# A change to a kernel

A Trainium2 kernel in raw Bass. Each change is traced through the code before it is run; then its result is given, and at the end why.

## The inputs

From the reference program:

~~~python
kernel_name = 'mk_adaln_ffn_d1_seqx_r4_f74301'
_drawn_inputs = setup_inputs
def setup_inputs(seed: int=0):
    np.random.seed(seed)
    _w = jnp.asarray
    def _rec_inputs():
        import jax
        import jax.numpy as jnp
        _rk = jax.random.key(seed)
        x = -1.394e-06 + 0.9999 * jax.random.normal(jax.random.fold_in(_rk, 1), (16, 256, 512), jnp.float32)
        _lenS = 256 - jax.random.randint(jax.random.fold_in(_rk, 7), (16,), 0, max(1, 256 // 4) + 1, jnp.int32)
        _lenS2 = 256 - jax.random.randint(jax.random.fold_in(_rk, 8), (16,), 0, max(1, 256 // 4) + 1, jnp.int32)
        cond_2048 = -0.00499425 + 1.0058 * jax.random.normal(jax.random.fold_in(_rk, 11), (16, 512), jnp.float32)
        return (x, cond_2048)
    x, cond_2048 = _rec_inputs()
    def _L0_cond_setup():
        import jax, jax.numpy as jnp
        import numpy as np
        B, T, D = (16, 128, 512)
        key = jax.random.key(seed)
        k0, k1, k2, k3 = jax.random.split(key, 4)
        scale = 1.0 / np.sqrt(D)
        return {'initial_state': jax.random.normal(k0, (B, D), jnp.float32), 'inputs': jax.random.normal(k1, (B, T, D), jnp.float32), 'W_ih': jax.random.normal(k2, (D, 3 * D), jnp.float32) * scale, 'W_hh': jax.random.normal(k3, (D, 3 * D), jnp.float32) * scale, 'b_ih': jnp.zeros((3 * D,), jnp.float32), 'b_hh': jnp.zeros((3 * D,), jnp.float32)}
    _L0_cond_all = _L0_cond_setup()
    _L0_cond_in = {k: v for k, v in _L0_cond_all.items() if k in ('W_ih', 'W_hh', 'b_ih', 'b_hh')}
    del _L0_cond_all
    def _L0_ffn_setup():
        import jax, jax.numpy as jnp
        import numpy as np
        IN_F, OUT_F = (512, 512)
        N_EXPERTS, RANK, TOP_K = (8, 128, 2)
        key = jax.random.key(seed)
        k_x, k_r, k_a, k_b = jax.random.split(key, 4)
        hidden_states = jax.random.normal(k_x, (4, 1024, IN_F), dtype=jnp.float32)
        router_w = jax.random.normal(k_r, (IN_F, N_EXPERTS), dtype=jnp.float32) * IN_F ** (-0.5)
        Wa = jax.random.normal(k_a, (N_EXPERTS, IN_F, RANK), dtype=jnp.float32) * IN_F ** (-0.5)
        Wb = jax.random.normal(k_b, (N_EXPERTS, RANK, OUT_F), dtype=jnp.float32) * RANK ** (-0.5)
        return {'hidden_states': hidden_states, 'router_w': router_w, 'Wa': Wa, 'Wb': Wb}
    _L0_ffn_all = _L0_ffn_setup()
    _L0_ffn_in = {k: v for k, v in _L0_ffn_all.items() if k in ('router_w', 'Wa', 'Wb')}
    del _L0_ffn_all
    return {'x': x, 'cond_2048': cond_2048, 'L0_cond_W_ih': _L0_cond_in['W_ih'], 'L0_cond_W_hh': _L0_cond_in['W_hh'], 'L0_cond_b_ih': _L0_cond_in['b_ih'], 'L0_cond_b_hh': _L0_cond_in['b_hh'], 'L0_ffn_router_w': _L0_ffn_in['router_w'], 'L0_ffn_Wa': _L0_ffn_in['Wa'], 'L0_ffn_Wb': _L0_ffn_in['Wb']}
def setup_inputs(seed=0):
    import zlib
    import numpy as np
    out = dict(_drawn_inputs(seed))
    spreads = {'L0_cond_b_ih': (0.0, 0.1), 'L0_cond_b_hh': (0.0, 0.1)}
    factors = {}
    for name, (base, spread) in spreads.items():
        noise = np.random.default_rng([zlib.crc32(name.encode()), seed]).standard_normal(out[name].shape)
        drawn = base * np.exp(spread * noise) if base else spread * noise
        out[name] = jnp.asarray(drawn.astype(out[name].dtype))
    for name, factor in factors.items():
        out[name] = (out[name] * factor).astype(out[name].dtype)
    return out
~~~

## The kernel

This version passes the check below. Parts that the changes do not touch are left out, as marked.

~~~python
from contextlib import ExitStack
import concourse.bass as bass
from concourse import mybir
F32 = mybir.dt.float32
F16 = mybir.dt.float16
U32 = mybir.dt.uint32
ALU = mybir.AluOpType
ACT = mybir.ActivationFunctionType
P = 128
PART_SCALE = 128.0
PROD_SCALE = PART_SCALE * PART_SCALE
TERMS = ((0, 0), (0, 1), (1, 0))
NORM_FLOOR = 1e-12
HN, RG, ZG = 0, 1, 2
def wait(eng, sem, value):
    if value > 0:
        eng.wait_ge(sem, value)
def gru_moe_kernel(nc, x, cond, W_ih, W_hh, b_ih, b_hh, router_w, Wa, Wb, out):
    B, T, D = x.shape
    NE, _, R = Wa.shape
    K = D // P
    S = P // B
    NB = T // S
    DOWN, UP, ADD = S + 4, S + 5, S + 5
    AHEAD = 3
    FIRST = 3
# ... lines 27 to 29 left out
    with ExitStack() as ctx:
        def sb(name, shape, dt=F32):
            return ctx.enter_context(nc.sbuf_tensor(name, shape, dt))
        def ps(name, shape):
            return ctx.enter_context(nc.psum_tensor(name, shape, F32))
        def sem(name):
            return ctx.enter_context(nc.semaphore(name))
# ... lines 37 to 46 left out
        win = sb("win", [P, 2, K, K, P], F16)
        wa = sb("wa", [P, 2, K, NE, R], F16)
        wb = sb("wb", [P, 2, NE, D], F16)
        rw = sb("rw", [P, 2, K, NE], F16)
        bias_h = sb("bias_h", [P, 3, P])
        bias_i = sb("bias_i", [P, 3, P])
        bias_s = sb("bias_s", [P, 3, P])
        bias_hi = sb("bias_hi", [P, 3, P], F16)
        bias_own = sb("bias_own", [P, 3, P], F16)
        bias_row = sb("bias_row", [P, 3, P], F16)
        scale_rows = sb("scale_rows", [P, K, 32], F16)
        low_row = sb("low_row", [P, 1])
        step_rows = sb("step_rows", [P, 2])
        bias_n = sb("bias_n", [P, 32])
        bias_n_turned = sb("bias_n_turned", [P, 32])
        bias_n_scaled = sb("bias_n_scaled", [P, K])
        ones = sb("ones", [P, 1])
# ... lines 64 to 68 left out
        XIN, XS = 5, 3
# ... lines 70 to 76 left out
        HB = 3
        st = sb("st", [P, K, 32], F16)
        hparts = sb("hparts", [P, HB, K, S, 32], F16)
# ... lines 80 to 105 left out
        y32 = sb("y32", [P, P])
# ... lines 107 to 109 left out
        gates = [ps(f"gates{i}", [P, 4 * P]) for i in range(2)]
        zbank = ps("zbank", [P, 4 * P])
        pairs = [ps(f"pairs{i}", [P, 4 * P]) for i in range(2)]
        nbank = ps("nbank", [P, 4 * P])
        ybank = ps("ybank", [P, 4 * P])
        obank = ps("obank", [P, 4 * P])
        LAST = T - DOWN
        last_y, last_o = [ybank, zbank], [obank] + pairs + gates
        first_banks = [obank, ybank, obank]
        def n_at(b, m):
            return (nbank, obank, zbank, nbank)[m] if b == 0 else nbank
        def y_at(m):
            return ybank if m < LAST else last_y[(m - LAST) % 2]
        def o_at(m):
            return obank if m < LAST else last_o[(m - LAST) % len(last_o)]
        consts_ready = sem("consts_ready")
        cond_loaded = sem("cond_loaded")
        bias_loaded = sem("bias_loaded")
        bias_step = sem("bias_step")
        whh_loaded = [sem(f"whh{k}_loaded") for k in range(K)]
        wih_loaded = [sem(f"wih{k}_loaded") for k in range(K)]
        wa_loaded, wb_loaded, rw_loaded = sem("wa_loaded"), sem("wb_loaded"), sem("rw_loaded")
        hi_split = sem("hi_split")
        win_hi_split = sem("win_hi_split")
        win_scaled = sem("win_scaled")
        win_split = sem("win_split")
# ... lines 136 to 147 left out
        seeded = sem("seeded")
        gi_done = sem("gi_done")
        gi_ready = sem("gi_ready")
        z_seeded = sem("z_seeded")
# ... lines 152 to 174 left out
        wt_ready = sem("wt_ready")
        comb_step = sem("comb_step")
        y_done = sem("y_done")
        yhi_ready = sem("yhi_ready")
        y32_ready = sem("y32_ready")
        ylo_ready = sem("ylo_ready")
        o_done = sem("o_done")
        acc_done = sem("acc_done")
        out_sent = sem("out_sent")
        N_CONST = 22
        SQ_STEPS, TOP_STEPS, RN_STEPS, COMB_STEPS = 2, 2, 2, 4
        SPLITS = []
        def split_ih(k):
            for g in range(2):
                src = wih32[:, k, g, :].rearrange("p (j c) -> p j c", j=K)
                parts = [wx[:, p, k, :, g * P:(g + 1) * P] for p in range(2)]
                SPLITS.append((wih_loaded[k], 16, src, parts[0], [(src, parts[0], parts[1])]))
# ... lines 192 to 196 left out
        def win_parts(k):
            rows = wih32[:, k, 2, :].rearrange("p (j m c) -> p j m c", m=K, c=32)
            return rows, [win[:, p, k, :, :].rearrange("p m (j c) -> p j m c", c=32) for p in range(2)]
        for k in range(K):
            split_ih(k)
        N_IH_SPLITS = len(SPLITS)
        for k in range(K):
            split_hh(k)
        N_GRU_SPLITS = len(SPLITS)
        def split_wb(e):
            src = wb32[:, e, :]
            SPLITS.append((wb_loaded, 16, src, wb[:, 0, e, :], [(src, wb[:, 0, e, :], wb[:, 1, e, :])]))
# ... lines 209 to 214 left out
        LATE = 2
        SPLITS.append((rw_loaded, 16 * K, rw32[:, :, :], rw[:, 0, :, :],
                       [(rw32[:, :, :], rw[:, 0, :, :], rw[:, 1, :, :])]))
        N_RW_SPLITS = len(SPLITS)
# ... lines 219 to 224 left out
                wa_split_at[NE // 2] = len(SPLITS)
            for e in range(half * NE // 2, (half + 1) * NE // 2):
                split_wb(e)
                wb_split_at[e] = len(SPLITS)
        def splits_before(n):
            return sum(len(SPLITS[i][4]) for i in range(n))
        X_AT = 6
        def past(n):
            return n // S % HB
        block = ctx.enter_context(nc.Block())
        @block.sync
        def _(sp):
            def load_x(b):
                wait(sp, acc_done, (b - XIN) * NE + 1)
                loaded = first_loaded[b] if b < FIRST else xin_loaded[b % 2]
                sp.dma_start(xin[:, b % XIN, :], x_blocks[b]).then_inc(loaded, 16)
            def turn_x(b):
                sp.wait_ge(xlo_ready, b + 1)
                wait(sp, pair_done, S // 2 * (b - XS + 1))
                wait(sp, gi_done, K * (b - XS + 1))
                for part in range(2):
                    sp.dma_start_transpose(xs[:, b % XS, part, :, :], xh[:, b % 2, part, :]).then_inc(x_turned[b % 2], 16)
            def store(f):
                sp.wait_ge(acc_done, (f + 1) * NE)
                sp.dma_start(out_blocks[f], outb[:, :]).then_inc(out_sent, 16)
            def load_hh(k):
                for j in range(K):
                    d0 = j * P + k * 32
                    sp.dma_start(whh32[32 * j:32 * j + 32, k, :, :, :].rearrange("p g j c -> p (g j c)"),
                                 W_hh[d0:d0 + 32, :]).then_inc(whh_loaded[k], 16)
            def load_wa(k):
                for j in range(K):
                    d0 = j * P + k * 32
                    sp.dma_start(wa32[k][32 * j:32 * j + 32, :, :],
                                 Wa[:, d0:d0 + 32, :].rearrange("e p r -> p e r")).then_inc(wa_loaded, 16)
            load_x(0)
            sp.wait_ge(consts_ready, 2)
            for j in range(K):
                sp.dma_start(cond_sb[32 * j:32 * j + B, :], cond[:, j * P:(j + 1) * P]).then_inc(cond_loaded, 16)
                for tile, vector in ((bias_h, b_hh), (bias_i, b_ih)):
                    sp.dma_start(tile[32 * j:32 * j + 2, :, :],
                                 vector.rearrange("(o g j c) -> j o g c", o=1, g=3, j=K)[j].broadcast_to([2, 3, P])
                                 ).then_inc(bias_loaded, 16)
                n0 = 2 * D + j * P
                sp.dma_start(bias_n[32 * j:32 * j + K, :], b_ih[n0:n0 + P].rearrange("(m c) -> m c", c=32)
                             ).then_inc(bias_loaded, 16)
            load_x(1)
            for k in range(K):
                load_hh(k)
            load_x(2)
            for k in range(K):
                sp.dma_start(rw32[:, k, :], router_w.rearrange("(j k c) e -> k j c e", j=K, k=K)[k]
                             ).then_inc(rw_loaded, 16)
            sp.wait_ge(weights_split, splits_before(N_IH_SPLITS))
            sp.wait_ge(win_split, K)
            sp.dma_start(wb32, Wb.rearrange("e r n -> r e n")).then_inc(wb_loaded, 16)
            load_wa(0)
            load_wa(1)
            load_x(3)
            sp.wait_ge(weights_split, splits_before(N_GRU_SPLITS))
            load_wa(2)
            load_wa(3)
            for i in range(NB + 2):
                if i >= 2:
                    store(i - 2)
                if i + 4 < NB:
                    load_x(i + 4)
                if i + 3 < NB:
                    turn_x(i + 3)
            sp.wait_ge(out_sent, 16 * NB)
        @block.gpsimd
        def _(pool):
# ... lines 297 to 327 left out
            def split_x(b, half, n):
                of = slice(half * D // 2, (half + 1) * D // 2)
                pool.wait_ge(xhi_ready, b + 1)
                pool.wait_ge(x_scaled, b - 2)
                pool.wait_ge(both_parts_ready, 2 * (n + 2))
                low = nc.gpsimd.tensor_tensor(xh[:, b % 2, 1, of], x128[:, of], xh[:, b % 2, 0, of], ALU.subtract)
                if half:
                    low.then_inc(xlo_ready, 1)
            def fold_squares(f, n):
                pool.wait_ge(sq_ready, f + 1)
                if n < T:
                    pool.wait_ge(both_parts_ready, 2 * (n + 2))
                nc.gpsimd.tensor_tensor(sq2[:, :], sq[:, 0:2 * P], sq[:, 2 * P:4 * P], ALU.add).then_inc(sq_step, 1)
            def add_squares(f, n):
                pool.wait_ge(sq_step, f * SQ_STEPS + 1)
                wait(pool, logits_done, f)
                if n < T:
                    pool.wait_ge(both_parts_ready, 2 * (n + 2))
                nc.gpsimd.tensor_tensor(sqs[:, :], sq2[:, 0:P], sq2[:, P:2 * P], ALU.add).then_inc(sq_step, 1)
            def low_y(m):
                pool.wait_ge(yhi_ready, m + 1)
                pool.wait_ge(y32_ready, m + 1)
                wait(pool, o_done, m - 1)
                nc.gpsimd.tensor_tensor(y[:, m % 2, 1, :], y32[:, :], y[:, m % 2, 0, :], ALU.subtract
                                        ).then_inc(ylo_ready, 1)
            def invert_norm(f):
                r0, most = f * RN_STEPS, NORM_FLOOR * PROD_SCALE
                pool.wait_ge(router_read, f + 1)
                nc.gpsimd.tensor_scalar(normf[:, :], router[:, NE:NE + 1], PROD_SCALE, most * most, ALU.mult, ALU.max
                                        ).then_inc(rnorm_step, 1)
                pool.wait_ge(rnorm_step, r0 + 1)
                wait(pool, wt_ready, f)
                nc.gpsimd.tensor_tensor(rnorm[:, :], normf[:, :], root_pow[:, :], ALU.pow).then_inc(rnorm_step, 1)
            def gaps(f):
                pool.wait_ge(top_step, f * TOP_STEPS + 1)
                wait(pool, wt_ready, f)
                nc.gpsimd.tensor_tensor(gap[:, 0:1], top[:, 0:1], top[:, 1:2], ALU.subtract).then_inc(gap_ready, 1)
                nc.gpsimd.tensor_tensor(gap[:, 1:2], top[:, 1:2], top[:, 0:1], ALU.subtract).then_inc(gap_ready, 1)
                pool.wait_ge(top_step, (f + 1) * TOP_STEPS)
                nc.gpsimd.tensor_copy(top_no[:, :], top_at[:, :]).then_inc(gap_ready, 1)
            def combine(f):
                c0 = f * COMB_STEPS
                pool.wait_ge(wt_ready, f + 1)
                nc.gpsimd.tensor_scalar(wts[:, :], wt[:, :], 1 / PROD_SCALE, None, ALU.mult).then_inc(comb_step, 1)
                pool.wait_ge(comb_step, c0 + 1)
                pool.wait_ge(gap_ready, 3 * (f + 1))
                for t in range(2):
                    nc.gpsimd.tensor_scalar(pick[:, t, :], expert_no[:, :], top_no[:, t:t + 1], wts[:, t:t + 1],
                                            ALU.is_equal, ALU.mult).then_inc(comb_step, 1)
                pool.wait_ge(comb_step, c0 + 3)
                wait(pool, acc_done, f * NE)
                nc.gpsimd.tensor_tensor(comb[:, :], pick[:, 0, :], pick[:, 1, :], ALU.add).then_inc(comb_step, 1)
            for k in range(K):
                split_win(k)
            def beside(n):
                i, s = n // S, n % S
                if s == 1 and 1 <= i:
                    fold_squares(i - 1, n)
                if s == 2 and 1 <= i:
                    add_squares(i - 1, n)
                if s == X_AT + 1 and i + 3 < NB:
                    split_x(i + 3, 0, n)
                if s == 0 and 1 <= i and i + 2 < NB:
                    split_x(i + 2, 1, n)
                if 0 <= n - DOWN:
                    low_y(n - DOWN)
                if s == 3 and 1 <= i:
                    invert_norm(i - 1)
                    gaps(i - 1)
                if s == 4 and 1 <= i:
                    combine(i - 1)
            def last_experts():
                fold_squares(NB - 1, T)
                add_squares(NB - 1, T)
                for m in range(LAST, T):
                    low_y(m)
                    if m == LAST + 3:
                        invert_norm(NB - 1)
                        gaps(NB - 1)
                    if m == LAST + 4:
                        combine(NB - 1)
            for n in range(T):
                beside(n)
            last_experts()
        @block.scalar
        def _(act):
            for k in range(K):
                act.dma_start(wih32[:, k, :, :].rearrange("p g n -> p (g n)"), W_ih[k * P:(k + 1) * P, :]
                              ).then_inc(wih_loaded[k], 16)
            def split_win(k):
                rows, (hi, _) = win_parts(k)
                act.wait_ge(wih_loaded[k], 16)
                nc.scalar.activation(hi, rows, ACT.Copy, scale=PART_SCALE).then_inc(win_hi_split, 1)
                wait(act, win_split, k)
                nc.scalar.activation(x128[:, :], wih32[:, k, 2, :], ACT.Copy, scale=PART_SCALE).then_inc(win_scaled, 1)
            def split_weights(n):
                loaded, count, src, hi, _ = SPLITS[n]
                act.wait_ge(loaded, count)
                nc.scalar.activation(hi, src, ACT.Copy, scale=PART_SCALE).then_inc(hi_split, 1)
            def split_first(b):
                act.wait_ge(first_turned, b + 1)
                nc.scalar.activation(xs[:, b, 0, :, :].rearrange("p k t -> p (k t)"), first_banks[b][:, :], ACT.Copy,
                                     scale=PART_SCALE).then_inc(xhi_ready, 1)
            def split_x(b):
                act.wait_ge(xin_loaded[b % 2], 16 * ((b - FIRST) // 2 + 1))
                wait(act, x_turned[b % 2], 32 * ((b - FIRST) // 2))
                nc.scalar.activation(xh[:, b % 2, 0, :], xin[:, b % XIN, :], ACT.Copy, scale=PART_SCALE
                                     ).then_inc(xhi_ready, 1)
            def scale_x(b):
                wait(act, xlo_ready, b)
                act.wait_ge(win_split, K)
                nc.scalar.activation(x128[:, :], xin[:, b % XIN, :], ACT.Copy, scale=PART_SCALE).then_inc(x_scaled, 1)
            def seed(n):
                q = n % 2
                act.wait_ge(pair_done, n // 2 + 1)
                wait(act, rh_turned, n - 1)
                nc.scalar.activation(gates[n % 2][:, 0:2 * P], pairs[n // 2 % 2][:, 0:2 * P], ACT.Copy,
                                     scale=step_rows[:, q:q + 1]).then_inc(seeded, 1)
            def seed_z(n):
                q = n % 2
                act.wait_ge(pair_done, n // 2 + 1)
                wait(act, z_turned, n)
                nc.scalar.activation(zbank[:, 0:P], pairs[n // 2 % 2][:, 2 * P:3 * P], ACT.Copy,
                                     scale=step_rows[:, q:q + 1]).then_inc(z_seeded, 1)
            def add_gi_bias(b, m):
                act.wait_ge(gi_done, K * b + m + 1)
                if b >= 2 and m == 1:
                    act.wait_ge(logits_done, b - 1)
                nc.scalar.activation(gi_n[:, b % 2, m, :], n_at(b, m)[:, 0:P], ACT.Identity,
                                     bias=bias_n_scaled[:, m:m + 1]).then_inc(gi_ready, 1)
            def copy_high(n):
                act.wait_ge(hhi_ready, n + 2)
                nc.scalar.activation(hparts[:, past(n), :, n % S, 0:B], st[:, :, 0:B], ACT.Copy
                                     ).then_inc(both_parts_ready, 1)
            def gru_step(n):
                act.wait_ge(rh_summed, n + 1)
                nc.scalar.activation(rr[:, :], pre[:, RG, :, :].rearrange("p k b -> p (k b)"), ACT.Sigmoid,
                                     scale=1 / PROD_SCALE).then_inc(r_ready, 1)
                act.wait_ge(z_summed, n + 1)
                zpre = pre[:, ZG, :, :].rearrange("p k b -> p (k b)")
                nc.scalar.activation(zz[:, :, :].rearrange("p k b -> p (k b)"), zpre, ACT.Sigmoid,
                                     scale=1 / PROD_SCALE).then_inc(z_ready, 1)
                nc.scalar.activation(omz[:, :], zpre, ACT.Sigmoid, scale=-1 / PROD_SCALE)
                act.wait_ge(npre_ready, n + 1)
                nc.scalar.activation(nn[:, :], npre[:, :, :].rearrange("p k b -> p (k b)"), ACT.Tanh,
                                     scale=1 / PROD_SCALE).then_inc(n_ready, 1)
                if n + 1 < T:
                    seed_z(n + 1)
            def square(f):
                wait(act, sq_step, (f - 1) * SQ_STEPS + 1)
                act.wait_ge(h_ready, (f + 1) * S + 1)
                nc.scalar.activation(sq[:, :], hist[:, f % HB, :, :, :].rearrange("p k s b -> p (k s b)"), ACT.Square
                                     ).then_inc(sq_ready, 1)
            def gather_states(f, part):
                act.wait_ge(both_parts_ready, 2 * ((f + 1) * S + 1))
                wait(act, logits_done, f)
                nc.scalar.activation(hf[:, part, :, :].rearrange("p k (s b) -> p (k s) b", b=B),
                                     hparts[:, f % HB, :, :, part * B:(part + 1) * B].rearrange(
                                         "p k s b -> p (k s) b"), ACT.Copy).then_inc(hf_ready, 1)
            def read_router(f):
                act.wait_ge(logits_done, f + 1)
                wait(act, top_step, f * TOP_STEPS)
                wait(act, rnorm_step, f * RN_STEPS)
                nc.scalar.activation(router[:, :], nbank[:, P:P + NE + 1], ACT.Copy).then_inc(router_read, 1)
            def weigh(f):
                act.wait_ge(rnorm_step, (f + 1) * RN_STEPS)
                act.wait_ge(gap_ready, 3 * f + 2)
                wait(act, comb_step, f * COMB_STEPS)
                nc.scalar.activation(wt[:, :], gap[:, :], ACT.Sigmoid, scale=rnorm[:, :]).then_inc(wt_ready, 1)
            def split_y(m):
                act.wait_ge(y_done, m + 1)
                wait(act, o_done, m - 1)
                nc.scalar.activation(y[:, m % 2, 0, :], y_at(m)[:, 0:P], ACT.Copy, scale=1 / PART_SCALE
                                     ).then_inc(yhi_ready, 1)
                wait(act, ylo_ready, m)
                nc.scalar.activation(y32[:, :], y_at(m)[:, 0:P], ACT.Copy, scale=1 / PART_SCALE).then_inc(y32_ready, 1)
            def beside(n):
                i, s = n // S, n % S
                if s == 3 and 1 <= i <= NB:
                    read_router(i - 1)
                if 0 <= n - DOWN < T:
                    split_y(n - DOWN)
                if n + 2 < T:
                    seed(n + 2)
                if s == 0 and 1 <= i <= NB:
                    square(i - 1)
                if s in (1, 2) and 1 <= i <= NB:
                    gather_states(i - 1, s - 1)
                if s == 4 and 1 <= i <= NB:
                    weigh(i - 1)
                if s % 2 and i + 1 < NB:
                    add_gi_bias(i + 1, s // 2)
                if s == X_AT and i + 3 < NB:
                    split_x(i + 3)
                    scale_x(i + 3)
                if n == 0:
                    split_first(2)
                if 0 <= n - LATE < len(SPLITS) - N_GRU_SPLITS:
                    split_weights(N_GRU_SPLITS + n - LATE)
            def last_experts():
                square(NB - 1)
                for m in range(LAST, T):
                    split_y(m)
                    if m in (LAST, LAST + 1):
                        gather_states(NB - 1, m - LAST)
                    if m == LAST + 2:
                        read_router(NB - 1)
                    if m == LAST + 4:
                        weigh(NB - 1)
            act.wait_ge(consts_ready, 4)
            nc.scalar.activation(table_use[:, :], ones[:, :], ACT.Sigmoid)
            split_first(0)
# ... lines 540 to 543 left out
            for n in range(N_IH_SPLITS, N_GRU_SPLITS):
                split_weights(n)
                if n == N_IH_SPLITS + 2:
                    split_first(1)
                if n == N_IH_SPLITS + 3:
                    act.wait_ge(bias_step, 2)
                    add_gi_bias(0, 0)
                    add_gi_bias(0, 1)
                    add_gi_bias(0, 2)
            add_gi_bias(0, 3)
            copy_high(-1)
            act.wait_ge(consts_ready, N_CONST)
            act.wait_ge(primed, 2)
            seed(0)
            act.wait_ge(gi_ready, K - 1)
            seed_z(0)
# ... lines 560 to 566 left out
        def _(dve):
            def split_first(b):
                hi, lo = [xs[:, b, part, :, :].rearrange("p k t -> p (k t)") for part in range(2)]
                dve.wait_ge(xhi_ready, b + 1)
                nc.vector.scalar_tensor_tensor(out=lo, in0=first_banks[b][:, :], scalar=PART_SCALE, in1=hi,
                                               op0=ALU.mult, op1=ALU.subtract).then_inc(xlo_ready, 1)
            def split_weights(n):
                dve.wait_ge(hi_split, n + 1)
                for src, hi, lo in SPLITS[n][4]:
                    nc.vector.scalar_tensor_tensor(out=lo, in0=src, scalar=PART_SCALE, in1=hi, op0=ALU.mult,
                                                   op1=ALU.subtract).then_inc(weights_split, 1)
# ... lines 578 to 598 left out
            def high_low(n):
                dve.wait_ge(h_ready, n + 2)
                nc.vector.tensor_tensor(hparts[:, past(n), :, n % S, B:2 * B], hist[:, past(n), :, n % S, :],
                                        st[:, :, 0:B], ALU.subtract).then_inc(both_parts_ready, 1)
# ... lines 603 to 613 left out
            def gru_step(n):
# ... lines 615 to 628 left out
                nc.vector.tensor_tensor(rhn[:, :, :].rearrange("p k b -> p (k b)"), rr[:, :],
                                        pre[:, HN, :, :].rearrange("p k b -> p (k b)"), ALU.mult).then_inc(rhn_ready, 1)
                if n % S == 0:
                    dve.wait_ge(gi_ready, K * (n // S + 1))
# ... lines 633 to 638 left out
                nc.vector.scalar_tensor_tensor(out=u[:, :], in0=nn[:, :], scalar=PART_SCALE, in1=omz[:, :],
                                               op0=ALU.mult, op1=ALU.mult).then_inc(u_ready, 1)
                dve.wait_ge(u_ready, n + 1)
                uu = u[:, :].rearrange("p (k b) -> p k b", b=B)
                nc.vector.tensor_tensor(st[:, :, 0:B], uu, v[:, :, :], ALU.add).then_inc(hhi_ready, 1)
                nc.vector.tensor_tensor(hist[:, past(n), :, n % S, :], uu, v[:, :, :], ALU.add).then_inc(h_ready, 1)
                high_low(n)
            def rank_experts(f):
                dve.wait_ge(router_read, f + 1)
                wait(dve, gap_ready, 3 * f)
                nc.vector.max(top[:, :], router[:, 0:NE]).then_inc(top_step, 1)
                dve.wait_ge(top_step, f * TOP_STEPS + 1)
                nc.vector.max_index(top_at[:, :], top[:, :], router[:, 0:NE]).then_inc(top_step, 1)
            def add_expert(m):
                f, e = m // NE, m % NE
                dve.wait_ge(o_done, m + 1)
                if e == 0:
                    dve.wait_ge(comb_step, (f + 1) * COMB_STEPS)
                if e == NE - 1:
                    wait(dve, out_sent, 16 * f)
                wait(dve, acc_done, m)
                nc.vector.scalar_tensor_tensor(out=(outb if e == NE - 1 else acc)[:, :], in0=o_at(m)[:, :],
                                               scalar=comb[:, e:e + 1],
                                               in1=(xin[:, f % XIN, :] if e == 0 else acc[:, :]),
                                               op0=ALU.mult, op1=ALU.add).then_inc(acc_done, 1)
            def beside(n):
                i, s = n // S, n % S
                if 0 <= n - ADD < T:
                    add_expert(n - ADD)
                if s == 3 and 1 <= i <= NB:
                    rank_experts(i - 1)
                if n == 0:
                    split_first(2)
                if 0 <= n - 1 - LATE < len(SPLITS) - N_GRU_SPLITS:
                    split_weights(N_GRU_SPLITS + n - 1 - LATE)
            def last_experts():
                for m in range(LAST, T):
                    add_expert(m - 1)
                    if m == LAST + 3:
                        rank_experts(NB - 1)
                add_expert(T - 1)
            split_first(0)
            for n in range(N_GRU_SPLITS):
                if n == N_IH_SPLITS:
# ... lines 683 to 692 left out
        def _(pe):
            def turned(b, k, part):
                return xs[:, b % XS, part, k, :]
            def turn_first(b):
                pe.wait_ge(first_loaded[b], 16)
                if b == 2:
                    pe.wait_ge(gi_ready, K)
                for k in range(K):
                    mm = nc.tensor.transpose(first_banks[b][:, k * P:(k + 1) * P], xin[:, b, k * P:(k + 1) * P],
                                             ident[:, :])
                mm.then_inc(first_turned, 1)
            def wait_turned(b):
                if b < FIRST:
                    pe.wait_ge(xlo_ready, b + 1)
                else:
                    pe.wait_ge(x_turned[b % 2], 32 * ((b - FIRST) // 2 + 1))
            def pair_part(p, half):
                bank, b, t0 = pairs[p % 2], 2 * p // S, 2 * p % S * B
                if half == 0:
                    wait(pe, seeded, 2 * (p - 1))
                    wait(pe, z_seeded, 2 * (p - 1))
                    for j in range(K):
                        nc.tensor.matmul(bank[32 * j:32 * j + 32, 0:3 * P], scale_rows[:, j, :],
                                         bias_row[:, :, :].rearrange("p g c -> p (g c)"), start=True, stop=False,
                                         skip_group_check=True)
                    wait_turned(b)
                for k in (2 * half, 2 * half + 1):
                    for ph, pw in TERMS:
                        for j in range(K):
                            mm = nc.tensor.matmul(bank[32 * j:32 * j + 32, P:3 * P], turned(b, k, ph)[:, t0:t0 + 2 * B],
                                                  wx[:, pw, k, j, :], start=False, stop=(k == K - 1),
                                                  skip_group_check=True)
                if half:
                    mm.then_inc(pair_done, 1)
            def n_part(b, m, half):
                for i in range(6 * half, 6 * half + 6):
                    k, (ph, pw) = i // len(TERMS), TERMS[i % len(TERMS)]
                    if i == 0:
                        wait_turned(b)
                        if b or m == K - 1:
                            pe.wait_ge(gi_ready, K * b + m if b else 1)
                    if b >= 2 and m == 2 and i == 0:
                        pe.wait_ge(router_read, b - 1)
                    for j in range(K):
                        own = slice(32 * j, 32 * j + 32)
                        mm = nc.tensor.matmul(n_at(b, m)[own, 0:P], win[:, pw, k, m, own], turned(b, k, ph),
                                              start=(i == 0), stop=(i == 11), skip_group_check=True)
                if half:
                    mm.then_inc(gi_done, 1)
            def state_part(n):
                g = gates[n % 2]
                prior = hparts[:, past(n - 1), :, (n - 1) % S, :]
                pe.wait_ge(seeded, n + 1)
                pe.wait_ge(hhi_ready, n + 1)
                for k in range(K):
                    if n == 0:
                        pe.wait_ge(weights_split, splits_before(N_IH_SPLITS + 3 * (k + 1)))
                    for j in range(K):
                        nc.tensor.matmul(g[32 * j:32 * j + 32, 0:2 * P], st[:, k, :], whh[:, 1, k, j, 0:2 * P],
                                         start=False, stop=False, skip_group_check=True)
                pe.wait_ge(both_parts_ready, 2 * (n + 1))
                for k in range(K):
                    for j in range(K):
                        mm = nc.tensor.matmul(g[32 * j:32 * j + 32, 0:2 * P], prior[:, k, :], whh[:, 0, k, j, 0:2 * P],
                                              start=False, stop=(k == K - 1), skip_group_check=True)
                mm.then_inc(rh_done, 1)
                pe.wait_ge(z_seeded, n + 1)
                for k in range(K):
                    for j in range(K):
                        nc.tensor.matmul(zbank[32 * j:32 * j + 32, 0:P], st[:, k, :], whh[:, 1, k, j, 2 * P:3 * P],
                                         start=False, stop=False, skip_group_check=True)
                for k in range(K):
                    for j in range(K):
                        mm = nc.tensor.matmul(zbank[32 * j:32 * j + 32, 0:P], prior[:, k, :],
                                              whh[:, 0, k, j, 2 * P:3 * P], start=False, stop=(k == K - 1),
                                              skip_group_check=True)
                mm.then_inc(z_done, 1)
            def route(f):
                if f == 0:
                    pe.wait_ge(weights_split, splits_before(N_RW_SPLITS))
                if f == NB - 2:
                    pe.wait_ge(gi_ready, K * NB)
                wait(pe, router_read, f)
                pe.wait_ge(sq_step, (f + 1) * SQ_STEPS)
                nc.tensor.matmul(nbank[:, P + NE:P + NE + 1], sqs[:, :], ones[:, :], start=True, stop=True,
                                 skip_group_check=True)
                pe.wait_ge(hf_ready, 2 * (f + 1))
                n = 0
                for k in range(K):
                    for ph, pw in TERMS:
                        mm = nc.tensor.matmul(nbank[:, P:P + NE], hf[:, ph, k, :], rw[:, pw, k, :], start=(n == 0),
                                              stop=(n == 3 * K - 1), skip_group_check=True)
                        n += 1
                mm.then_inc(logits_done, 1)
            def expert_down(m):
                f, e = m // NE, m % NE
                wait(pe, yhi_ready, m if m <= LAST else m - 1)
                wait(pe, y32_ready, m if m <= LAST else m - 1)
                if m == LAST + 1:
                    pe.wait_ge(z_turned, T)
                if e == 0:
                    pe.wait_ge(both_parts_ready, 2 * ((f + 1) * S + 1))
                if m in wa_split_at:
                    pe.wait_ge(weights_split, splits_before(wa_split_at[m]))
                n = 0
                for k in range(K):
                    for ph, pw in TERMS:
                        for j in range(K):
                            own = slice(32 * j, 32 * j + 32)
                            mm = nc.tensor.matmul(y_at(m)[own, 0:P], wa[:, pw, k, e, own],
                                                  hparts[:, f % HB, k, :, ph * B:(ph + 1) * B],
                                                  start=(n == 0), stop=(n == 3 * K - 1), skip_group_check=True)
                        n += 1
                mm.then_inc(y_done, 1)
            def expert_up(m):
                pe.wait_ge(ylo_ready, m + 1)
                if m <= LAST:
                    wait(pe, acc_done, m)
                elif m < LAST + len(last_o):
                    pe.wait_ge(seeded, T)
                    pe.wait_ge(z_turned, T)
                    pe.wait_ge(rh_turned, T)
                else:
                    pe.wait_ge(acc_done, m - len(last_o) + 1)
                if m in wb_split_at:
                    pe.wait_ge(weights_split, splits_before(wb_split_at[m]))
                for n, (ph, pw) in enumerate(TERMS):
                    for j in range(K):
                        own = slice(32 * j, 32 * j + 32)
                        mm = nc.tensor.matmul(o_at(m)[own, :], y[:, m % 2, ph, own], wb[:, pw, m % NE, :],
                                              start=(n == 0), stop=(n == 2), skip_group_check=True)
                mm.then_inc(o_done, 1)
            def beside(n):
                i, s = n // S, n % S
                if 0 <= n - DOWN < T:
                    expert_down(n - DOWN)
                if i + 1 < NB:
                    n_part(i + 1, s // 2, s % 2)
                if 0 <= n - UP < T:
                    expert_up(n - UP)
                if n + AHEAD < T:
                    pair_part((n + AHEAD) // 2, (n + 1) % 2)
                if s == 3 and 1 <= i <= NB:
                    route(i - 1)
                if n == 0:
                    turn_first(2)
            def last_experts():
                expert_down(LAST)
                expert_down(LAST + 1)
                for m in range(LAST - 1, T):
                    expert_up(m)
                    if m + 3 < T:
                        expert_down(m + 3)
                    if m == LAST + 1:
                        route(NB - 1)
            pe.wait_ge(consts_ready, N_CONST)
            zeros = st[:, :, :].rearrange("p k c -> p (k c)")
            for g in gates:
                for c in range(2):
                    mm = nc.tensor.matmul(g[:, c * P:(c + 1) * P], zeros, zeros, start=(c == 0), stop=(c == 1),
                                          skip_group_check=True)
                mm.then_inc(primed, 1)
            pe.wait_ge(ident_step, 2)
            turn_first(0)
            turn_first(1)
            pe.wait_ge(win_split, K)
            for m in range(K):
                n_part(0, m, 0)
                n_part(0, m, 1)
            pe.wait_ge(bias_step, 7)
            pe.wait_ge(weights_split, splits_before(N_IH_SPLITS))
            pair_part(0, 0)
            pair_part(0, 1)
            pair_part(1, 0)
            for n in range(T):
                state_part(n)
                beside(n)
            last_experts()
_INS = ['x', 'cond_2048', 'L0_cond_W_ih', 'L0_cond_W_hh', 'L0_cond_b_ih', 'L0_cond_b_hh', 'L0_ffn_router_w',
        'L0_ffn_Wa', 'L0_ffn_Wb']
def kernel(**inputs):
# ... lines 874 to 878 left out
    for name in _INS:
        a = np.ascontiguousarray(inputs[name])
        arrays[f"in_{name}"] = a
        args.append(nc.dram_tensor(f"in_{name}", a.shape, mybir.dt.from_np(a.dtype), kind="ExternalInput").ap())
    shape = inputs['x'].shape
    args.append(nc.dram_tensor("out_0", shape, F32, kind="ExternalOutput").ap())
# ... lines 885 to 887 left out
~~~

## The check

Each version is built for the chip and then run in the instruction-level simulator with its race detector on. The run must end, and the outputs must be finite and agree with the reference within bounds. A version can fail by a data race, a semaphore race, a deadlock, NaN or inf, wrong values, a read of memory that it has not written, or a refusal by the build. The simulator fills memory that was never written with NaN and refuses most reads of bytes that still belong to an earlier tile.

## Change 1, to the kernel above

~~~diff
--- before.py
+++ after.py
@@ -54,6 +54,7 @@
         bias_hi = sb("bias_hi", [P, 3, P], F16)
         bias_own = sb("bias_own", [P, 3, P], F16)
         bias_row = sb("bias_row", [P, 3, P], F16)
+        bias_sums = sb("bias_sums", [P, 2 * P])
         scale_rows = sb("scale_rows", [P, K, 32], F16)
         low_row = sb("low_row", [P, 1])
         step_rows = sb("step_rows", [P, 2])
@@ -114,7 +115,7 @@
         ybank = ps("ybank", [P, 4 * P])
         obank = ps("obank", [P, 4 * P])
         LAST = T - DOWN
-        last_y, last_o = [ybank, zbank], [obank] + pairs + gates
+        last_y, last_o = [zbank, ybank], [obank] + pairs + gates
         first_banks = [obank, ybank, obank]
         def n_at(b, m):
             return (nbank, obank, zbank, nbank)[m] if b == 0 else nbank
@@ -126,6 +127,9 @@
         cond_loaded = sem("cond_loaded")
         bias_loaded = sem("bias_loaded")
         bias_step = sem("bias_step")
+        bias_done = sem("bias_done")
+        bias_kept = sem("bias_kept")
+        bias_put = sem("bias_put")
         whh_loaded = [sem(f"whh{k}_loaded") for k in range(K)]
         wih_loaded = [sem(f"wih{k}_loaded") for k in range(K)]
         wa_loaded, wb_loaded, rw_loaded = sem("wa_loaded"), sem("wb_loaded"), sem("rw_loaded")
@@ -228,7 +232,7 @@
                 wb_split_at[e] = len(SPLITS)
         def splits_before(n):
             return sum(len(SPLITS[i][4]) for i in range(n))
-        X_AT = 6
+        X_AT = 5
         def past(n):
             return n // S % HB
         block = ctx.enter_context(nc.Block())
@@ -385,10 +389,8 @@
                     fold_squares(i - 1, n)
                 if s == 2 and 1 <= i:
                     add_squares(i - 1, n)
-                if s == X_AT + 1 and i + 3 < NB:
-                    split_x(i + 3, 0, n)
-                if s == 0 and 1 <= i and i + 2 < NB:
-                    split_x(i + 2, 1, n)
+                if s in (0, 4) and 1 <= i and i + 2 < NB:
+                    split_x(i + 2, s // 4, n)
                 if 0 <= n - DOWN:
                     low_y(n - DOWN)
                 if s == 3 and 1 <= i:
@@ -396,19 +398,13 @@
                     gaps(i - 1)
                 if s == 4 and 1 <= i:
                     combine(i - 1)
-            def last_experts():
-                fold_squares(NB - 1, T)
-                add_squares(NB - 1, T)
-                for m in range(LAST, T):
-                    low_y(m)
-                    if m == LAST + 3:
-                        invert_norm(NB - 1)
-                        gaps(NB - 1)
-                    if m == LAST + 4:
-                        combine(NB - 1)
             for n in range(T):
                 beside(n)
-            last_experts()
+            fold_squares(NB - 1, T)
+            add_squares(NB - 1, T)
+            invert_norm(NB - 1)
+            gaps(NB - 1)
+            combine(NB - 1)
         @block.scalar
         def _(act):
             for k in range(K):
@@ -449,6 +445,12 @@
                 wait(act, z_turned, n)
                 nc.scalar.activation(zbank[:, 0:P], pairs[n // 2 % 2][:, 2 * P:3 * P], ACT.Copy,
                                      scale=step_rows[:, q:q + 1]).then_inc(z_seeded, 1)
+            def keep_biases():
+                act.wait_ge(bias_done, 1)
+                nc.scalar.activation(bias_sums[:, :], pairs[1][:, P:3 * P], ACT.Copy).then_inc(bias_kept, 1)
+            def put_biases(p):
+                act.wait_ge(z_seeded, 2 * (p - 1))
+                nc.scalar.activation(pairs[p % 2][:, P:3 * P], bias_sums[:, :], ACT.Copy).then_inc(bias_put, 1)
             def add_gi_bias(b, m):
                 act.wait_ge(gi_done, K * b + m + 1)
                 if b >= 2 and m == 1:
@@ -499,26 +501,31 @@
                 wait(act, o_done, m - 1)
                 nc.scalar.activation(y[:, m % 2, 0, :], y_at(m)[:, 0:P], ACT.Copy, scale=1 / PART_SCALE
                                      ).then_inc(yhi_ready, 1)
-                wait(act, ylo_ready, m)
-                nc.scalar.activation(y32[:, :], y_at(m)[:, 0:P], ACT.Copy, scale=1 / PART_SCALE).then_inc(y32_ready, 1)
+                if m < LAST:
+                    wait(act, ylo_ready, m)
+                    nc.scalar.activation(y32[:, :], y_at(m)[:, 0:P], ACT.Copy, scale=1 / PART_SCALE
+                                         ).then_inc(y32_ready, 1)
             def beside(n):
                 i, s = n // S, n % S
-                if s == 3 and 1 <= i <= NB:
+                if s == 3 and 1 <= i:
                     read_router(i - 1)
-                if 0 <= n - DOWN < T:
+                if 0 <= n - DOWN:
                     split_y(n - DOWN)
                 if n + 2 < T:
                     seed(n + 2)
-                if s == 0 and 1 <= i <= NB:
-                    square(i - 1)
-                if s in (1, 2) and 1 <= i <= NB:
-                    gather_states(i - 1, s - 1)
-                if s == 4 and 1 <= i <= NB:
-                    weigh(i - 1)
+                if s % 2 == 0 and n + 4 < T:
+                    put_biases(n // 2 + 2)
                 if s % 2 and i + 1 < NB:
                     add_gi_bias(i + 1, s // 2)
+                if s == 0 and 1 <= i:
+                    square(i - 1)
+                if s in (1, 2) and 1 <= i:
+                    gather_states(i - 1, s - 1)
+                if s == 4 and 1 <= i:
+                    weigh(i - 1)
                 if s == X_AT and i + 3 < NB:
                     split_x(i + 3)
+                if s == X_AT + 2 and i + 3 < NB:
                     scale_x(i + 3)
                 if n == 0:
                     split_first(2)
@@ -530,7 +537,7 @@
                     split_y(m)
                     if m in (LAST, LAST + 1):
                         gather_states(NB - 1, m - LAST)
-                    if m == LAST + 2:
+                    if m == LAST + 3:
                         read_router(NB - 1)
                     if m == LAST + 4:
                         weigh(NB - 1)
@@ -550,6 +557,7 @@
                     add_gi_bias(0, 0)
                     add_gi_bias(0, 1)
                     add_gi_bias(0, 2)
+                    keep_biases()
             add_gi_bias(0, 3)
             copy_high(-1)
             act.wait_ge(consts_ready, N_CONST)
@@ -649,6 +657,11 @@
                 nc.vector.max(top[:, :], router[:, 0:NE]).then_inc(top_step, 1)
                 dve.wait_ge(top_step, f * TOP_STEPS + 1)
                 nc.vector.max_index(top_at[:, :], top[:, :], router[:, 0:NE]).then_inc(top_step, 1)
+            def split_y(m):
+                dve.wait_ge(yhi_ready, m + 1)
+                nc.vector.scalar_tensor_tensor(out=y[:, m % 2, 1, :], in0=y_at(m)[:, 0:P], scalar=1 / PART_SCALE,
+                                               in1=y[:, m % 2, 0, :], op0=ALU.mult, op1=ALU.subtract
+                                               ).then_inc(ylo_ready, 1)
             def add_expert(m):
                 f, e = m // NE, m % NE
                 dve.wait_ge(o_done, m + 1)
@@ -673,6 +686,7 @@
                     split_weights(N_GRU_SPLITS + n - 1 - LATE)
             def last_experts():
                 for m in range(LAST, T):
+                    split_y(m)
                     add_expert(m - 1)
                     if m == LAST + 3:
                         rank_experts(NB - 1)
@@ -709,12 +723,9 @@
             def pair_part(p, half):
                 bank, b, t0 = pairs[p % 2], 2 * p // S, 2 * p % S * B
                 if half == 0:
-                    wait(pe, seeded, 2 * (p - 1))
-                    wait(pe, z_seeded, 2 * (p - 1))
-                    for j in range(K):
-                        nc.tensor.matmul(bank[32 * j:32 * j + 32, 0:3 * P], scale_rows[:, j, :],
-                                         bias_row[:, :, :].rearrange("p g c -> p (g c)"), start=True, stop=False,
-                                         skip_group_check=True)
+                    if p == 1:
+                        pe.wait_ge(bias_kept, 1)
+                    wait(pe, bias_put, p - 1)
                     wait_turned(b)
                 for k in (2 * half, 2 * half + 1):
                     for ph, pw in TERMS:
@@ -724,6 +735,14 @@
                                                   skip_group_check=True)
                 if half:
                     mm.then_inc(pair_done, 1)
+            def put_first_biases():
+                pe.wait_ge(bias_step, 7)
+                for bank in pairs:
+                    for j in range(K):
+                        mm = nc.tensor.matmul(bank[32 * j:32 * j + 32, 0:3 * P], scale_rows[:, j, :],
+                                              bias_row[:, :, :].rearrange("p g c -> p (g c)"), start=True, stop=True,
+                                              skip_group_check=True)
+                mm.then_inc(bias_done, 1)
             def n_part(b, m, half):
                 for i in range(6 * half, 6 * half + 6):
                     k, (ph, pw) = i // len(TERMS), TERMS[i % len(TERMS)]
@@ -733,10 +752,8 @@
                             pe.wait_ge(gi_ready, K * b + m if b else 1)
                     if b >= 2 and m == 2 and i == 0:
                         pe.wait_ge(router_read, b - 1)
-                    for j in range(K):
-                        own = slice(32 * j, 32 * j + 32)
-                        mm = nc.tensor.matmul(n_at(b, m)[own, 0:P], win[:, pw, k, m, own], turned(b, k, ph),
-                                              start=(i == 0), stop=(i == 11), skip_group_check=True)
+                    mm = nc.tensor.matmul(n_at(b, m)[:, 0:P], win[:, pw, k, m, :], turned(b, k, ph),
+                                          start=(i == 0), stop=(i == 11), skip_group_check=True)
                 if half:
                     mm.then_inc(gi_done, 1)
             def state_part(n):
@@ -786,10 +803,13 @@
                 mm.then_inc(logits_done, 1)
             def expert_down(m):
                 f, e = m // NE, m % NE
-                wait(pe, yhi_ready, m if m <= LAST else m - 1)
-                wait(pe, y32_ready, m if m <= LAST else m - 1)
-                if m == LAST + 1:
+                if m == LAST:
                     pe.wait_ge(z_turned, T)
+                elif m <= LAST + 1:
+                    wait(pe, yhi_ready, min(m, LAST))
+                    wait(pe, y32_ready, min(m, LAST))
+                else:
+                    pe.wait_ge(ylo_ready, m - 1)
                 if e == 0:
                     pe.wait_ge(both_parts_ready, 2 * ((f + 1) * S + 1))
                 if m in wa_split_at:
@@ -797,11 +817,9 @@
                 n = 0
                 for k in range(K):
                     for ph, pw in TERMS:
-                        for j in range(K):
-                            own = slice(32 * j, 32 * j + 32)
-                            mm = nc.tensor.matmul(y_at(m)[own, 0:P], wa[:, pw, k, e, own],
-                                                  hparts[:, f % HB, k, :, ph * B:(ph + 1) * B],
-                                                  start=(n == 0), stop=(n == 3 * K - 1), skip_group_check=True)
+                        mm = nc.tensor.matmul(y_at(m)[:, 0:P], wa[:, pw, k, e, :],
+                                              hparts[:, f % HB, k, :, ph * B:(ph + 1) * B],
+                                              start=(n == 0), stop=(n == 3 * K - 1))
                         n += 1
                 mm.then_inc(y_done, 1)
             def expert_up(m):
@@ -817,10 +835,8 @@
                 if m in wb_split_at:
                     pe.wait_ge(weights_split, splits_before(wb_split_at[m]))
                 for n, (ph, pw) in enumerate(TERMS):
-                    for j in range(K):
-                        own = slice(32 * j, 32 * j + 32)
-                        mm = nc.tensor.matmul(o_at(m)[own, :], y[:, m % 2, ph, own], wb[:, pw, m % NE, :],
-                                              start=(n == 0), stop=(n == 2), skip_group_check=True)
+                    mm = nc.tensor.matmul(o_at(m)[:, :], y[:, m % 2, ph, :], wb[:, pw, m % NE, :],
+                                          start=(n == 0), stop=(n == 2))
                 mm.then_inc(o_done, 1)
             def beside(n):
                 i, s = n // S, n % S
@@ -828,12 +844,12 @@
                     expert_down(n - DOWN)
                 if i + 1 < NB:
                     n_part(i + 1, s // 2, s % 2)
+                if s == 3 and 1 <= i:
+                    route(i - 1)
                 if 0 <= n - UP < T:
                     expert_up(n - UP)
                 if n + AHEAD < T:
                     pair_part((n + AHEAD) // 2, (n + 1) % 2)
-                if s == 3 and 1 <= i <= NB:
-                    route(i - 1)
                 if n == 0:
                     turn_first(2)
             def last_experts():
@@ -857,9 +873,10 @@
             turn_first(1)
             pe.wait_ge(win_split, K)
             for m in range(K):
+                if m == K - 1:
+                    put_first_biases()
                 n_part(0, m, 0)
                 n_part(0, m, 1)
-            pe.wait_ge(bias_step, 7)
             pe.wait_ge(weights_split, splits_before(N_IH_SPLITS))
             pair_part(0, 0)
             pair_part(0, 1)
~~~

### Trace

1. The diff in order:
- `bias_sums` [128, 256] F32 is added to SBUF, 1 KiB per partition.
- `last_y` becomes `[zbank, ybank]`.
- `bias_done`, `bias_kept`, `bias_put` are new semaphores.
- `X_AT` goes from 6 to 5; Pool's `split_x` runs at s = 0 and 4; `scale_x` moves to s = 7.
- Pool's tail loses `low_y` for m ≥ LAST.
- ACT gains `keep_biases` and `put_biases`, reorders `beside`, skips `y32` for m ≥ LAST, and reads the last router one trip later.
- DVE gains `split_y`, which writes `y[:, m % 2, 1]` and increments `ylo_ready`.
- PE's `pair_part` loses the bias matmuls and the `seeded`/`z_seeded` waits; `put_first_biases` is new.
- `n_part`, `expert_down`, `expert_up` use full 128-column weights; the latter two lose `skip_group_check`.
- `expert_down` gets new waits; `route` moves ahead of `expert_up`.

2. Sizes: B=16, T=256, D=512, K=4, S=8, NB=32, NE=8, DOWN=12, UP=ADD=13, LAST=244.

3. Do the pair matmuls, all `start=False`, add onto ACT's biases? `put_first_biases` writes columns 0:3P of both banks on all four 32-row groups with `start=True`. The Trainium skill's PSUM page states that ACT writes leave the written bits alone and a matmul without the first flag adds where the bit is set. Nothing clears `pairs` until the final experts. Columns 0:P keep the bias, since `pair_part` only writes P:3P. The values hold.

4. Counts of `bias_put`: `put_biases(n // 2 + 2)` runs for even n ≤ 250, so p = 2..127, 126 increments. `pair_part(p)` waits p-1: 1 for p=2, 126 for p=127. For p=2, `put_biases` waits `z_seeded` 2, raised by `seed_z(1)` in `gru_step(0)`; PE needs it in `beside(1)`. Middle trip p=50: PE n=97 waits 49, and ACT n=96 supplies the 49th. The counts agree.

5. Do the removed waits leave the bank's reader exposed? PE runs `state_part(n)` at n=2p-3 before `pair_part(p, 0)`, and that waits `seeded` and `z_seeded` at n+1 = 2p-2, exactly the deleted counts. ACT's own overwrite follows its reads in ACT's strict FIFO and waits `z_seeded`. `bias_sums` is read first in `put_biases(2)`; `z_seeded` 2 needs `z_turned` 1, hence PE past `pair_part(1, 0)`, which waited `bias_kept`. That closes the own-engine read after write.

6. Startup: PE waits `bias_step` 7 before `n_part(0, 3)`; ACT waits `bias_done` partway through the hh splits. The producer, `prepare_bias`, is left out, so whether steps 3 to 7 need later `hi_split` increments is not settled here. ACT already waits `bias_step` 2 at that place.

7. X split: for b=3, ACT writes high at n=5 and `x128` at n=7; Pool subtracts at n=8 and n=12; `n_part(3, 0, 0)` needs the turned block at n=16. `scale_x(4)` at n=15 waits `xlo_ready` 4, which Pool's n=12 half supplies. For the last b=31, Pool runs at n=232 and 236 and PE reads from n=240. Reuse of `x128` is guarded by `xlo_ready`.

8. Full-width matmuls: `win[:, pw, k, m, :]`, `wa[..., e, :]` and `y[:, m % 2, ph, :]` each supply 128 stationary columns; output rows equal the former four 32-row pieces. Output widths are 128 or 512 fp32, within a bank. Each unskipped group runs consecutively from start to stop, and prior groups in those banks end with `stop`. `route` still follows `n_part` at s=3, and `add_gi_bias(b, 1)` still waits for logits.

9. Tail banks: `expert_down(244)` takes `zbank` after `z_turned` 256. `expert_down(245)` takes `ybank` and waits `yhi_ready` 244 and `y32_ready` 244; `y32` is raised exactly 244 times. `expert_down(246)` waits `ylo_ready` 245, which should mean DVE's `split_y(244)` read `zbank`. The totals fit if increments arrive in order.

10. Are they in order? `ylo_ready` now has two incrementers. Pool's `low_y` raises it for m=0..243, the last in Pool's `beside(255)`. DVE's `split_y` raises it from m=244. PE's `expert_up(243)` does `pe.wait_ge(ylo_ready, m + 1)`, that is 244, meaning Pool's `low_y(243)`. Can DVE's `split_y(244)` come first?

11. DVE's chain backwards: `split_y(244)` does `dve.wait_ge(yhi_ready, m + 1)` = 245. ACT's `split_y(244)` waits `y_done` 245 and `o_done` 243. `y_done` 245 is PE's `expert_down(244)`, issued before `expert_up(243)`, waiting `z_turned` 256 and the final state. `o_done` 243 is `expert_up(242)`, which of `ylo_ready` needs only 243, so Pool's `low_y(242)`. DVE's preceding `add_expert(242)` needs only `o_done` 243 and DVE's own `acc_done` 242.

12. ACT's other predecessors: `split_y(243)` waits `ylo_ready` 243 before writing `y32`. For m=244 the guarded block `if m < LAST:` is skipped, and with it the `wait(act, ylo_ready, m)` that would have demanded 244. `square(31)` waits `sq_step` 61, from Pool's `fold_squares(30)` at n=249, before `low_y(243)`. Pool's own later `fold_squares(31)` feeds `route(31)`, reached by PE only at m=245 in its tail loop, after `expert_up(243)`. `expert_down(245)` waits `y32_ready` 244, Pool's input and not its result. No printed wait puts `low_y(243)` ahead of `split_y(244)`.

13. So with 243 Pool increments in, either `low_y(243)` or `split_y(244)` can raise the semaphore to 244. In the second order PE multiplies `y[:, 1, 1, :]` while Pool may still be writing it. The old code kept all of these increments on Pool in order. By contrast, `xlo_ready` also passes from DVE to Pool, but `scale_x(3)` waits `xlo_ready` 3 and Pool waits `x_scaled`, so that handover is ordered.

14. Weighing: the bias restore, x timetable and wide matmuls hold; startup rests partly on an unseen producer. The handover of `ylo_ready` from Pool to DVE at m=243/244 is unordered on the printed lines. The data overlap on `y` is its consequence, so the expected first report is the ambiguous wait in `expert_up(243)`, a semaphore race.

Verdict before the run: it fails with a semaphore race (chance of passing: 14 in 100).

### Result

The version failed with a semaphore race.

~~~text
SemaphoreRace: DVE (I-15394) increments semaphore 170:ylo_ready from 244 to 245 and is not ordered after PE (I-46323)'s wait for it >= 244, which can be met by Pool (I-2463) (incremented it to 244) and also by this update: on hardware the wait may pass after either.
~~~

## Trying a fix

Step 13 already found this fault: PE I-46323 waits for `ylo_ready` 244 in `expert_up(243)`, Pool I-2463 is `low_y(243)`, and DVE I-15394 is `split_y(244)`. The repair tried here orders DVE's first increment after Pool's last; a wait in DVE's `split_y` does so.

~~~diff
--- before.py
+++ after.py
@@ -660,4 +660,5 @@
             def split_y(m):
                 dve.wait_ge(yhi_ready, m + 1)
+                dve.wait_ge(ylo_ready, m)
                 nc.vector.scalar_tensor_tensor(out=y[:, m % 2, 1, :], in0=y_at(m)[:, 0:P], scalar=1 / PART_SCALE,
                                                in1=y[:, m % 2, 0, :], op0=ALU.mult, op1=ALU.subtract
~~~

At m=244 the new wait needs all 244 Pool increments, so every DVE increment follows those that PE counted. Later trips wait only for DVE's own earlier ones. Pool's `low_y(243)` needs `yhi_ready` and `y32_ready` 244 and `o_done` 242, none of which depends on DVE's `split_y(244)`, so no cycle arises. The tail's banks and counts also fit; a fault hidden behind the first is the remaining risk. Chance of passing: 87 in 100.

The patched version passed the check.

The run confirms that the wait orders the handover and brings no deadlock or further report; the patched version was not run on a chip. The patch cures the fault and keeps the split on DVE. It gives up only the chance for `split_y(244)` to run before `low_y(243)` ends. A wait for `ylo_ready` 244 in ACT's `split_y(244)`, before its first activation, should also do, but was not run.

## Why change 1 failed

The rule behind the message: an update that a wait did not count races when it can meet that wait and is ordered neither after that wait nor after the increments that the wait counted. Before the change Pool's own order protected the count.

On a chip, DVE arriving first would let PE read `y[:, 1, 1, :]` before Pool's subtract lands, giving wrong output. That order is allowed by the code, not run; Pool was first in the simulated run.

The trace in hindsight. The verdict was right. Steps 10 to 13 decided it. Recounted: LAST = 256 - 12 = 244, 126 increments of `bias_put`, waits 1 to 126, `yhi_ready` 245: all hold.

Step 9's proviso, "if increments arrive in order", was rightly taken up in step 10. One detail is off without changing the verdict. Step 11 has `expert_down(244)` wait for the final state, but 244 % 8 is 4, so the `if e == 0:` wait is skipped and its one wait is `z_turned` 256. Step 12 is right that the ACT wait is skipped, but keeping it would not have ordered DVE: that wait stands after the activation that raises `yhi_ready` to 245.

Step 6 rested on the left-out `prepare_bias`. The patched version keeps the bias restore, x timetable and wide matmuls, so its pass settles the startup doubt for the simulator.

To carry over. When a change moves the last trips of a producer to another engine but keeps its semaphore, check, for each wait on one of the old engine's counts, that the new engine's first increment is ordered after that wait or after the increments that the wait counted; otherwise add a wait that orders it so, or give the new engine its own semaphore.
